# A change to a kernel

A Trainium2 kernel in Tile. Each change is traced through the code before it is run; then its result is given, and at the end why.

## The inputs

From the reference program:

~~~python
kernel_name = 'mk_recurrent_d1_jaxref_r8_b58ba0'
_drawn_inputs = setup_inputs
def setup_inputs(seed: int=0):
    np.random.seed(seed)
    _w = jnp.asarray
    def _L0_attn_setup():
        import jax, jax.numpy as jnp
        import numpy as np
        EMBED_DIM = 256
        NUM_HEADS = 32
        HEAD_DIM = EMBED_DIM // NUM_HEADS
        BATCH = 2
        SEQ_LEN = 256
        key = jax.random.key(seed)
        ks = jax.random.split(key, 5)
        scale = 1.0 / np.sqrt(EMBED_DIM)
        x = jax.random.normal(ks[0], (BATCH, SEQ_LEN, EMBED_DIM), dtype=jnp.float32)
        Wq = jax.random.normal(ks[1], (EMBED_DIM, EMBED_DIM), dtype=jnp.float32) * scale
        Wk = jax.random.normal(ks[2], (EMBED_DIM, EMBED_DIM), dtype=jnp.float32) * scale
        Wv = jax.random.normal(ks[3], (EMBED_DIM, EMBED_DIM), dtype=jnp.float32) * scale
        Wo = jax.random.normal(ks[4], (EMBED_DIM, EMBED_DIM), dtype=jnp.float32) * scale
        return {'x': x, 'Wq': Wq, 'Wk': Wk, 'Wv': Wv, 'Wo': Wo}
    _L0_attn_in = _L0_attn_setup()
    def _L0_ffn_setup():
        import jax, jax.numpy as jnp
        import numpy as np
        N_GROUP = 8
        TOPK_GROUP = 3
        TOP_K = 6
        ROUTED_SCALE = 1.0
        key = jax.random.key(seed)
        ks = jax.random.split(key, 8)
        B, S, H, I, E = (2, 256, 256, 128, 32)
        SI = 2 * I
        s = 0.02
        return {'hidden_states': jax.random.normal(ks[0], (B, S, H), jnp.float32), 'gate_weight': jax.random.normal(ks[1], (E, H), jnp.float32) * s, 'w1': jax.random.normal(ks[2], (E, I, H), jnp.float32) * s, 'w2': jax.random.normal(ks[3], (E, H, I), jnp.float32) * s, 'w3': jax.random.normal(ks[4], (E, I, H), jnp.float32) * s, 'sw1': jax.random.normal(ks[5], (SI, H), jnp.float32) * s, 'sw2': jax.random.normal(ks[6], (H, SI), jnp.float32) * s, 'sw3': jax.random.normal(ks[7], (SI, H), jnp.float32) * s}
    _L0_ffn_in = _L0_ffn_setup()
    _d = {'L0_attn_x': _L0_attn_in['x'], 'L0_attn_Wq': _L0_attn_in['Wq'], 'L0_attn_Wk': _L0_attn_in['Wk'], 'L0_attn_Wv': _L0_attn_in['Wv'], 'L0_attn_Wo': _L0_attn_in['Wo'], 'L0_ffn_gate_weight': _L0_ffn_in['gate_weight'], 'L0_ffn_w1': _L0_ffn_in['w1'], 'L0_ffn_w2': _L0_ffn_in['w2'], 'L0_ffn_w3': _L0_ffn_in['w3'], 'L0_ffn_sw1': _L0_ffn_in['sw1'], 'L0_ffn_sw2': _L0_ffn_in['sw2'], 'L0_ffn_sw3': _L0_ffn_in['sw3']}
    _x0 = _d['L0_attn_x']
    _d['L0_attn_x'] = jax.random.normal(jax.random.fold_in(jax.random.key(seed), 1), (8, 512, 256), dtype=_x0.dtype)
    del _x0
    return _d
def setup_inputs(seed=0):
    import zlib
    import numpy as np
    out = dict(_drawn_inputs(seed))
    spreads = {}
    factors = {'L0_attn_Wq': 7.196,
     'L0_attn_Wk': 7.267,
     'L0_attn_Wv': 7.167,
     'L0_attn_Wo': 7.189,
     'L0_ffn_gate_weight': 8.0,
     'L0_ffn_w1': 8.0,
     'L0_ffn_w2': 8.0,
     'L0_ffn_w3': 8.0,
     'L0_ffn_sw1': 7.606,
     'L0_ffn_sw2': 7.551,
     'L0_ffn_sw3': 7.53}
    for name, (base, spread) in spreads.items():
        noise = np.random.default_rng([zlib.crc32(name.encode()), seed]).standard_normal(out[name].shape)
        drawn = base * np.exp(spread * noise) if base else spread * noise
        out[name] = jnp.asarray(drawn.astype(out[name].dtype))
    for name, factor in factors.items():
        out[name] = (out[name] * factor).astype(out[name].dtype)
    return out
~~~

## The kernel

This version passes the check below.

~~~python
import itertools
import math
from contextlib import ExitStack
import concourse.bass as bass
import concourse.tile as tile
from concourse import mybir
from concourse._compat import with_exitstack
from concourse.bass import ds
from concourse.masks import make_identity
F32 = mybir.dt.float32
F16 = mybir.dt.float16
I32 = mybir.dt.int32
AF = mybir.ActivationFunctionType
ALU = mybir.AluOpType
AX = mybir.AxisListType
PSUM = bass.MemoryType.PSUM
MARKS = {}
PROXY = lambda e: e
def mark(i, label):
    MARKS[i.ins.name] = label
    return i
DRAM = bass.MemoryType.DRAM
P = 128
H = 256
T = 4096
NE = 32
NG = 8
K = 6
GT = 4
NGRP = T // (P * GT)
BLOCKS = [1, 1, 2, 2, 1, 1]
CAPS = [128, 128, 256, 256, 128, 128]
LOW = [48, 48, 128, 128, 48, 48]
SIZE = [128, 256, 256]
BUF = [0, 1, 2, 1, 0, 2]
LIVE = 5
NDVE = 2
PLAN = """
x0 s n0 x1 z0 r0 n1@0 x2 W4@0 z1 r1 n2@0 W8@0 A g0 x3 r2 n3 g1 z2 z3 W20 B u16 L
r3 g2 u16 x4 g3 n4 a0 r4 c0 u2 c0 u2 c0 u2 c0 u2 g4 a1 x5 n5 r5 c1 u2 c1 u2 c1 u2 c1 u2 g5 u16
a2 c2 u2 c2 u2 c2 u2 c2 u2 a3 x6 n6 r6 c3 u2 c3 u2 c3 u2 c3 u2 g6 x7 n7 r7 g7 u16
a4 c4 u2 c4 u2 c4 u2 c4 u2 a5 c5 u2 c5 u2 c5 u2 c5 u2 u99 a6 a7
"""
NGT = 8
BIG = 262144.0
NEG = -1.0e30
LOWEST = -3.0e38
MARK = 3.0e38
WS = 16.0
IWS = 1.0 / 16.0
HS = 1.0 / 256.0
GS = 0.25
SM = 16.0 / math.sqrt(8.0)
TRIPLE = ((0, 0), (0, 1), (1, 0))
@with_exitstack
def moe_attention_kernel(ctx: ExitStack, tc: tile.TileContext, x, gate, wall, sw13, sw2, aw, out):
    nc = tc.nc
    V, A, G, PE, SP = map(PROXY, (nc.vector, nc.scalar, nc.gpsimd, nc.tensor, nc.sync))
    NB = len(BLOCKS)
    first = [sum(BLOCKS[:b]) for b in range(NB)]
    const = ctx.enter_context(tc.tile_pool(name="const", bufs=1))
    dram = ctx.enter_context(tc.tile_pool(name="dram", bufs=1, space=DRAM))
    def ct(shape, dtype, name):
        return const.tile(shape, dtype, tag=name, name=name)
    ident = ct([P, P], F16, "ident")
    tri = ct([P, P], F16, "tri")
    ones = ct([P, P], F16, "ones")
    mhalf = ct([P, 2], F32, "mhalf")
    base = ct([P, NB, NE], F16, "base")
    lim = ct([P, NB, NE], F16, "lim")
    flag = ct([P, NB], F32, "flag")
    gw = ct([P, 2, 2, NE], F16, "gw")
    AW = ct([P, 2, 4, 2, H], F16, "AW")
    Wh = [ct([P, 2, 768], F16, f"W{e}") for e in range(NE)]
    SW = ct([P, 2, 1024], F16, "SW")
    SW2 = ct([P, 2, 512], F16, "SW2")
    wk = ct([P, NGRP, GT, K], F32, "wk")
    gidx = ct([P, NGRP, GT, K], I32, "gidx")
    gdat = ct([P, GT, 16], F32, "gdat")
    edat = ct([P, GT, 34], F32, "edat")
    xs = [dram.tile([NE * n, 512], F16, name=f"xs{i}") for i, n in enumerate(SIZE)]
    xs = [xs[i] for i in BUF]
    ys = [dram.tile([NE * CAPS[b], H], F32, name=f"ys{b}") for b in range(NB)]
    comb = dram.tile([NGRP, P, GT, NE], F32, name="comb")
    psA = ctx.enter_context(tc.tile_pool(name="psA", bufs=2, space=PSUM))
    psY = ctx.enter_context(tc.tile_pool(name="psY", bufs=2, space=PSUM))
    psB = ctx.enter_context(tc.tile_pool(name="psB", bufs=4, space=PSUM))
    def bg(shape, dtype, name):
        return psB.tile(shape, dtype, tag="bg", name=name)
    main = ExitStack()
    moe = main.enter_context(tc.tile_pool(name="moe", bufs=2))
    live = main.enter_context(tc.tile_pool(name="live", bufs=LIVE))
    ep = main.enter_context(tc.tile_pool(name="ep", bufs=2))
    rp = main.enter_context(tc.tile_pool(name="route", bufs=1))
    start = ExitStack()
    wp = start.enter_context(tc.tile_pool(name="start", bufs=3))
    make_identity(nc, ident)
    V.memset(ones, 1.0)
    V.memset(tri, 1.0)
    G.affine_select(out=tri, in_=tri, compare_op=ALU.is_gt, fill=0.0, base=0, pattern=[[1, P]], channel_multiplier=-1)
    V.memset(mhalf, -0.5)
    V.memset(flag, 0.0)
    V.memset(gdat, LOWEST)
    V.memset(edat, LOWEST)
    bi = rp.tile([P, NE], I32, name="bi")
    G.iota(bi, pattern=[[1, NE]], base=0, channel_multiplier=0)
    for b in range(NB):
        V.tensor_scalar(base[:, b, :], bi, CAPS[b] / P, None, ALU.mult)
        V.tensor_scalar(lim[:, b, :], bi, 1.0, float(CAPS[b]), ALU.add, ALU.mult)
    zero = Wh[NE - 1][:, 1, :512]
    V.memset(zero, 0.0)
    def split(hi, lo, src, scale):
        A.activation(hi, src, AF.Copy, scale=scale)
        V.scalar_tensor_tensor(lo, src, scale, hi, ALU.mult, ALU.subtract)
    def zero_rows(b, eng, e0=0):
        n = CAPS[b] - LOW[b]
        v = xs[b][: NE * CAPS[b], :].rearrange("(e r) f -> r e f", e=NE)
        for q in range(e0, NE, 4):
            mark(eng.dma_start(v[LOW[b] :, q : q + 4, :], zero[:n].unsqueeze(1).to_broadcast([n, 4, 512])), f"Z{b}")
    def load_small():
        g32 = wp.tile([P, 2, NE], F32, tag="wst", name="g32")
        SP.dma_start(g32, gate)
        split(gw[:, 0], gw[:, 1], g32, WS)
    XS, xnT, M = {}, {}, {}
    def raw(g):
        return xnT[g].rearrange("p a b -> p (a b)").bitcast(F32).rearrange("p (t h) -> p t h", t=GT)
    def norm(g):
        xsg = ep.tile([P, GT, 512], F16, tag="XS", name=f"XS{g}", bufs=3)
        XS[g] = xsg
        xt = raw(g)
        mv = rp.tile([P, GT, 2], F32, tag="mv", name="mv", bufs=2)
        rs = rp.tile([P, GT], F32, tag="rs", name="rs", bufs=2)
        nb = rp.tile([P, GT], F32, tag="nb", name="nb", bufs=2)
        for h in range(2) if g == 0 else [None]:
            ts = range(GT) if h is None else range(h * 2, h * 2 + 2)
            part = slice(ts[0], ts[-1] + 1)
            for t in ts:
                st = rp.tile([P, 6], F32, tag="st", name="st", bufs=2)
                mark(V.bn_stats(st, xt[:, t, :]), f"N{g}")
                V.bn_aggr(mv[:, t, :], st)
            V.tensor_scalar(rs[:, part], mv[:, part, 1], 1e-5, None, ALU.add)
            if h is None:
                inverse_root(rs)
            else:
                G.tensor_tensor(rs[:, part], rs[:, part], mhalf, ALU.pow)
            V.scalar_tensor_tensor(nb[:, part], mv[:, part, 0], -1.0, rs[:, part], ALU.mult, ALU.mult)
            for t in ts:
                A.activation(xsg[:, t, :H], xt[:, t, :], AF.Identity, bias=nb[:, t : t + 1], scale=rs[:, t : t + 1])
                xn = rp.tile([P, H], F32, tag="xn", name="xn", bufs=2)
                if g < NDVE:
                    V.tensor_scalar(xn, xt[:, t, :], rs[:, t : t + 1], nb[:, t : t + 1], ALU.mult, ALU.add)
                else:
                    A.activation(xn, xt[:, t, :], AF.Identity, bias=nb[:, t : t + 1], scale=rs[:, t : t + 1])
                V.tensor_tensor(xsg[:, t, H:], xn, xsg[:, t, :H], ALU.subtract)
    def inverse_root(v):
        y = rp.tile([P, GT], F32, tag="iy", name="iy")
        a = rp.tile([P, GT], F32, tag="ia", name="ia")
        bits = y.bitcast(I32)
        V.tensor_scalar(bits, v.bitcast(I32), 1, None, ALU.logical_shift_right)
        V.tensor_scalar(bits, bits, -1.0, float(0x5F3759DF), ALU.mult, ALU.add)
        for i in range(3):
            V.tensor_tensor(a, y, y, ALU.mult)
            V.scalar_tensor_tensor(a, a, -0.5, v, ALU.mult, ALU.mult)
            V.scalar_tensor_tensor(v if i == 2 else y, a, 1.5, y, ALU.add, ALU.mult)
    def load_x(g, n):
        xnT[g] = live.tile([P, 4, 512], F16, tag="xnT", name=f"xnT{g}")
        xt = raw(g)
        for t in range(0, GT, n):
            r = (g * GT + t) * P
            mark(SP.dma_start(xt[:, t : t + n, :], x[r : r + n * P, :].rearrange("(t p) h -> p t h", p=P)), f"X{g}")
    SEL = {}
    def route(b, g):
        gi = g - first[b]
        xsg = XS[g]
        for h in range(2):
            tp = bg([P, 4, 256], F16, f"tp{g}_{h}")
            for t in range(2):
                for c in range(4):
                    PE.transpose(tp[:, c, t * P : t * P + P], xsg[:, h * 2 + t, c * P : c * P + P], ident)
            moved = A.copy(xnT[g][:, :, h * 256 : h * 256 + 256], tp)
        lp = bg([P, GT, NE], F32, f"lp{g}")
        for t in range(GT):
            n = 0
            for c in range(2):
                for xh, wh in TRIPLE:
                    PE.matmul(lp[:, t, :], xnT[g][:, xh * 2 + c, t * P : t * P + P], gw[:, wh, c, :], start=(n == 0), stop=(n == 5))
                    n += 1
        V.tensor_reduce(gdat[:, :, :NG], lp.rearrange("p t (g i) -> p t g i", g=NG), AX.X, ALU.max)
        m8 = rp.tile([P, GT, 8], F32, tag="m8", name="m8")
        gsel = rp.tile([P, GT, 16], F32, tag="sel", name="gsel")
        nmx = ep.tile([P, GT], F32, tag="nmx", name="nmx", bufs=LIVE)
        lg = ep.tile([P, GT, NE], F32, tag="lg", name="lg", bufs=LIVE)
        A.copy(lg, lp)
        for t in range(GT):
            V.max(m8[:, t, :], gdat[:, t, :NG])
        V.tensor_scalar(nmx, m8[:, :, 0], -IWS, None, ALU.mult)
        V.memset(m8[:, :, 3:], LOWEST)
        for t in range(GT):
            V.match_replace(gsel[:, t, :], m8[:, t, :], gdat[:, t, :], MARK)
        pen = rp.tile([P, GT, NG], F32, tag="pen", name="pen")
        V.tensor_scalar(pen, gsel[:, :, :NG], 1e38, NEG, ALU.is_lt, ALU.mult)
        V.tensor_tensor(
            edat[:, :, :NE].rearrange("p t (g i) -> p t g i", g=NG),
            lp.rearrange("p t (g i) -> p t g i", g=NG),
            pen.unsqueeze(3).to_broadcast([P, GT, NG, NE // NG]),
            ALU.add,
        )
        e8 = rp.tile([P, GT, 8], F32, tag="e8", name="e8")
        esel = rp.tile([P, GT, 34], F32, tag="sel", name="esel")
        for t in range(GT):
            V.max(e8[:, t, :], edat[:, t, :NE])
        V.memset(e8[:, :, K:], LOWEST)
        for t in range(GT):
            V.match_replace(esel[:, t, :], e8[:, t, :], edat[:, t, :], MARK)
        S = ep.tile([P, GT, NE], F16, tag="S", name=f"S{g}", bufs=LIVE)
        SEL[g] = S
        V.tensor_scalar(S, esel[:, :, :NE], 1e38, None, ALU.is_gt)
        rk = bg([P, GT, NE], F32, f"rk{g}")
        done = [base[:, b, :]] + [SEL[q][:, t, :] for q in range(first[b], g) for t in range(GT)]
        for t in range(GT):
            PE.matmul(rk[:, t, :], tri, S[:, t, :], start=True, stop=False)
            for n, s in enumerate(done):
                PE.matmul(rk[:, t, :], ones, s, start=False, stop=(n == len(done) - 1))
            done.append(S[:, t, :])
        cap = CAPS[b]
        pos = ep.tile([P, GT, NE], F32, tag="pos", name="pos", bufs=LIVE)
        V.scalar_tensor_tensor(pos, rk, 1.0, S, ALU.add, ALU.mult)
        beyond = rp.tile([P, GT, NE], F32, tag="sel", name="beyond")
        V.tensor_tensor(beyond, pos, lim[:, b, :].unsqueeze(1).to_broadcast([P, GT, NE]), ALU.is_gt)
        V.scalar_tensor_tensor(pos, beyond, BIG, pos, ALU.mult, ALU.add)
        p8 = ep.tile([P, GT, 8], F32, tag="p8", name="p8", bufs=LIVE)
        for t in range(GT):
            mark(V.max(p8[:, t, :], pos[:, t, :]), f"R{g}")
        six = ep.tile([P, GT, K], I32, tag="six", name=f"six{g}")
        V.tensor_scalar(six, p8[:, :, :K], -1.0, None, ALU.add)
        ANCHOR[g] = moved.ins, V.tensor_scalar(gidx[:, g], p8[:, :, :K], -1.0, float(NE * cap - 1), ALU.add, ALU.min).ins
        scat = []
        for t in range(GT):
            for k in range(K):
                i = G.indirect_dma_start(
                    out=xs[b][:], out_offset=bass.IndirectOffsetOnAxis(ap=six[:, t, k : k + 1], axis=0),
                    in_=xsg[:, t, :], in_offset=None, bounds_check=NE * cap - 1, oob_is_err=False,
                )
                scat.append(mark(i, f'S{g}'))
        for n, i in enumerate(scat):
            for q in SCAT.setdefault(b, []) + scat[:n]:
                tc.declare_no_dep(i.ins, q.ins, reason="each scatter writes rows of its own")
        SCAT[b] += scat
        if gi == BLOCKS[b] - 1:
            cn = bg([P, NE], F32, f"cn{b}")
            todo = [(SEL[q], t) for q in range(first[b], g + 1) for t in range(GT)]
            for n, (s, t) in enumerate(todo):
                PE.matmul(cn, ones, s[:, t, :], start=(n == 0), stop=(n == len(todo) - 1))
            V.tensor_reduce(flag[:, b : b + 1], cn, AX.X, ALU.max)
            V.tensor_scalar(flag[:, b : b + 1], flag[:, b : b + 1], float(cap), None, ALU.is_gt)
        WEIGH[g] = lg, nmx, S, pos, p8
    def weigh_exp(g, after):
        lg, nmx, S, pos, p8 = WEIGH[g]
        z = rp.tile([P, GT], F32, tag="z", name="z", bufs=2)
        with tc.issue_after(after):
            for t in range(GT):
                A.activation(lg[:, t, :], lg[:, t, :], AF.Exp, bias=nmx[:, t : t + 1], scale=IWS, accum_out=z[:, t : t + 1])
        WEIGH[g] = lg, z, S, pos, p8
    def weigh(g):
        ex, z, S, pos, p8 = WEIGH.pop(g)
        zs = rp.tile([P, GT], F32, tag="zs", name="zs")
        V.tensor_tensor(ex, ex, S, ALU.mult)
        V.tensor_reduce(zs, ex, AX.X, ALU.add)
        V.scalar_tensor_tensor(z, z, 1e-20, zs, ALU.mult, ALU.add)
        V.reciprocal(z, z)
        V.tensor_tensor(ex, ex, z.unsqueeze(2).to_broadcast([P, GT, NE]), ALU.mult)
        SP.dma_start(comb[g], ex)
        for t in range(GT):
            eq = rp.tile([P, K, NE], F32, tag="eq", name="eq")
            V.tensor_tensor(
                eq, pos[:, t, :].unsqueeze(1).to_broadcast([P, K, NE]), p8[:, t, :K].unsqueeze(2).to_broadcast([P, K, NE]), ALU.is_equal
            )
            V.tensor_tensor(eq, eq, ex[:, t, :].unsqueeze(1).to_broadcast([P, K, NE]), ALU.mult)
            V.tensor_reduce(wk[:, g, t, :], eq, AX.X, ALU.add)
    SCAT, WEIGH, ANCHOR = {}, {}, {}
    XL = {}
    WL = {}
    def attention_weights():
        for i in range(4):
            t32 = wp.tile([P, 2, H], F32, tag="wst", name=f"aw{i}")
            SP.dma_start(t32, aw[:, i])
            split(AW[:, 0, i], AW[:, 1, i], t32, 1.0)
    def shared_weights():
        for i in range(2):
            t32 = wp.tile([P, 512], F32, tag="wst", name=f"sw{i}")
            SP.dma_start(t32, sw13[:, i])
            split(SW[:, 0, i * 512 : i * 512 + 512], SW[:, 1, i * 512 : i * 512 + 512], t32, WS)
        t32 = wp.tile([P, 512], F32, tag="wst", name="sw2")
        SP.dma_start(t32, sw2)
        split(SW2[:, 0], SW2[:, 1], t32, WS)
    def expert_weights(e):
        w32 = wp.tile([P, 768], F32, tag="wst", name=f"w{e}")
        WL[e] = mark(SP.dma_start(w32, wall[:, e]), f'W')
        split(Wh[e][:, 0], Wh[e][:, 1], w32, WS)
    def product(dst, lhs, rhs):
        for m in range(2):
            n = 0
            for c in range(2):
                for a, b in TRIPLE:
                    PE.matmul(dst[:, m, :], lhs(a, c, m), rhs(b, c), start=(n == 0), stop=(n == 5))
                    n += 1
    def gram(g):
        M[g] = live.tile([P, 2, 2, H], F16, tag="M", name=f"M{g}")
        xsg = XS[g]
        ps = bg([P, 2, H], F32, f"G{g}")
        for m in range(2):
            n = 0
            for t in range(GT):
                for a, b in TRIPLE:
                    PE.matmul(ps[:, m, :], xsg[:, t, a * H + m * P : a * H + m * P + P], xsg[:, t, b * H : b * H + H], start=(n == 0), stop=(n == 11))
                    n += 1
        split(M[g][:, 0], M[g][:, 1], ps, GS)
    def attention(g):
        gm = M[g]
        def hl(name):
            return ep.tile([P, 2, 2, H], F16, tag="hl", name=name, bufs=1)
        ps = bg([P, 2, H], F32, f"T{g}")
        product(ps, lambda a, c, m: gm[:, a, c, m * P : m * P + P], lambda b, c: AW[:, b, 1, c, :])
        t1 = hl("t1")
        split(t1[:, 0], t1[:, 1], ps, GS)
        ps = bg([P, 2, H], F32, f"S{g}")
        product(ps, lambda a, c, m: AW[:, a, 0, c, m * P : m * P + P], lambda b, c: t1[:, b, c, :])
        mx = rp.tile([P, 2], F32, tag="mx", name="mx")
        mark(V.tensor_reduce(mx, ps, AX.X, ALU.max), f'A{g}')
        V.tensor_scalar(mx, mx, -SM, None, ALU.mult)
        sm = rp.tile([P, 2], F32, tag="sm", name="sm")
        for m in range(2):
            last = A.activation(ps[:, m, :], ps[:, m, :], AF.Exp, bias=mx[:, m : m + 1], scale=SM, accum_out=sm[:, m : m + 1])
        weigh_exp(g, last.ins)
        V.reciprocal(sm, sm)
        am = hl("am")
        for m in range(2):
            A.activation(am[:, 0, m, :], ps[:, m, :], AF.Copy, scale=sm[:, m : m + 1])
            V.scalar_tensor_tensor(am[:, 1, m, :], ps[:, m, :], sm[:, m : m + 1], am[:, 0, m, :], ALU.mult, ALU.subtract)
        ps = bg([P, 2, H], F32, f"U{g}")
        product(ps, lambda a, c, m: am[:, a, c, m * P : m * P + P], lambda b, c: AW[:, b, 3, c, :])
        um = hl("um")
        split(um[:, 0], um[:, 1], ps, 1.0)
        ps = bg([P, 2, H], F32, f"M{g}")
        product(ps, lambda a, c, m: AW[:, a, 2, c, m * P : m * P + P], lambda b, c: um[:, b, c, :])
        split(M[g][:, 0], M[g][:, 1], ps, 1.0)
    def layer1(ps1, ps3, w, xt):
        for m, ps in ((0, ps1), (1, ps3)):
            i = 0
            for c in range(2):
                for a, b in TRIPLE:
                    PE.matmul(ps, w(a, c, m), xt(b, c), start=(i == 0), stop=(i == 5))
                    i += 1
    def gated(pool, ps1, ps3, n, hi, lo, tag, bufs):
        s = pool.tile([P, n], F32, tag=tag, name="s", bufs=bufs)
        A.activation(s, ps1, AF.Silu, scale=IWS)
        h = pool.tile([P, n], F32, tag=tag, name="h", bufs=bufs)
        V.scalar_tensor_tensor(h, ps3, HS, s, ALU.mult, ALU.mult)
        A.copy(hi, h)
        V.tensor_tensor(lo, h, hi, ALU.subtract)
    def unit(b, u):
        cap = CAPS[b]
        ws = [Wh[(u * 256 + j * P) // cap] for j in range(2)]
        rows = slice(u * 256, u * 256 + 256)
        xt = moe.tile([P, 4, 256], F16, tag="xt", name=f"xt{b}_{u}", bufs=3)
        mark(SP.dma_start_transpose(out=xt[:], in_=xs[b][rows, :]), f"T{b}")
        ps = psA.tile([P, 2, 256], F32, tag="a", name=f"a{b}_{u}")
        for o in range(0, 256, cap):
            w = ws[o // P]
            layer1(
                ps[:, 0, o : o + cap], ps[:, 1, o : o + cap],
                lambda a, c, m: w[:, a, c * 256 + m * P : c * 256 + m * P + P],
                lambda a, c: xt[:, a * 2 + c, o : o + cap],
            )
        hh = moe.tile([P, 2, 256], F16, tag="hh", name="hh")
        gated(moe, ps[:, 0, :], ps[:, 1, :], 256, hh[:, 0, :], hh[:, 1, :], "m", 4)
        py = psY.tile([P, 2, H], F32, tag="y", name=f"y{b}_{u}")
        for j in range(2):
            for n, (a, q) in enumerate(TRIPLE):
                PE.matmul(py[:, j, :], hh[:, a, j * P : j * P + P], ws[j][:, q, 512:], start=(n == 0), stop=(n == 2))
        yt = moe.tile([P, 2, H], F32, tag="yt", name="yt")
        mark(A.copy(yt, py), f"Y{b}")
        SP.dma_start(ys[b][rows, :].rearrange("(j p) h -> p j h", p=P), yt)
    def shared(pool, xt, name):
        sh = pool.tile([P, 2, 2, 512], F16, tag="sh", name=f"sh{name}", bufs=1)
        for j in range(2):
            p1 = bg([P, 512], F32, f"s1{name}_{j}")
            p3 = bg([P, 512], F32, f"s3{name}_{j}")
            layer1(p1, p3, lambda a, c, m: SW[:, a, c * 512 + m * 256 + j * P : c * 512 + m * 256 + j * P + P], lambda a, c: xt[:, a * 2 + c, :])
            gated(pool, p1, p3, 512, sh[:, j, 0, :], sh[:, j, 1, :], "g", 2)
        return sh
    def outer(ps, xt, sh, m, t):
        n = 0
        for j in range(2):
            for a, q in TRIPLE:
                PE.matmul(ps[:, 0, :], sh[:, j, a, t * P : t * P + P], SW2[:, q, j * H : j * H + H], start=(n == 0), stop=(n == 5))
                n += 1
        n = 0
        for c in range(2):
            for a, q in TRIPLE:
                PE.matmul(ps[:, 1, :], xt[:, a * 2 + c, t * P : t * P + P], m[:, q, c, :], start=(n == 0), stop=(n == 5))
                n += 1
    def combine(b, g):
        sh = shared(late, xnT[g], f"c{g}")
        for t in range(GT):
            r = (g * GT + t) * P
            xr = late.tile([P, H], F32, tag="xr", name=f"xr{g}_{t}", bufs=3)
            SP.dma_start(xr, x[r : r + P, :])
            gt = []
            for k in range(K):
                gk = late.tile([P, H], F32, tag="gt", name=f"gt{g}_{t}_{k}", bufs=NGT)
                mark(G.indirect_dma_start(
                    out=gk[:], out_offset=None, in_=ys[b][:],
                    in_offset=bass.IndirectOffsetOnAxis(ap=gidx[:, g, t, k : k + 1], axis=0),
                ), f"G{g}")
                gt.append(gk)
            ps = bg([P, 2, H], F32, f"o{g}_{t}")
            outer(ps, xnT[g], sh, M[g], t)
            acc = late.tile([P, H], F32, tag="acc", name="acc", bufs=2)
            prev = ps[:, 0, :]
            for k in range(K):
                V.scalar_tensor_tensor(acc, gt[k], wk[:, g, t, k : k + 1], prev, ALU.mult, ALU.add)
                prev = acc
            finish(acc, ps, xr)
            SP.dma_start(out[r : r + P, :], xr)
            yield
    def finish(acc, ps, xr):
        A.activation(acc, acc, AF.Silu)
        V.tensor_tensor(acc, acc, ps[:, 1, :], ALU.mult)
        V.tensor_tensor(xr, acc, xr, ALU.add)
    of = [b for b in range(NB) for _ in range(BLOCKS[b])]
    work = iter([(b, u) for b in range(NB) for u in range(NE * CAPS[b] // 256)])
    experts = iter(range(NE))
    open_ = {}
    late = None
    def emit(what, n):
        nonlocal late
        if what == "x":
            load_x(n, 1 if n == 0 else 2 if n == 1 else 4)
        elif what == "s":
            load_small()
        elif what == "n":
            norm(n)
        elif what == "z":
            zero_rows(n, SP, NE // 2 if n == 3 else 0)
        elif what == "r":
            route(of[n], n)
        elif what == "k":
            weigh(n)
        elif what == "g":
            gram(n)
        elif what == "a":
            attention(n)
            weigh(n)
        elif what == "W":
            for e in itertools.islice(experts, n):
                expert_weights(e)
        elif what == "A":
            attention_weights()
        elif what == "B":
            shared_weights()
        elif what == "L":
            start.close()
            late = main.enter_context(tc.tile_pool(name="late", bufs=2))
        elif what == "u":
            for b, u in itertools.islice(work, n):
                unit(b, u)
        elif what == "c":
            if n not in open_:
                open_[n] = combine(of[n], n)
            next(open_[n])
    for step in PLAN.split():
        step, _, behind = step.partition("@")
        with ExitStack() as st:
            if behind:
                for i in ANCHOR[int(behind)]:
                    st.enter_context(tc.issue_after(i))
            emit(step[0], int(step[1:] or 0))
    for b, u in work:
        unit(b, u)
    for g in range(NGRP):
        for _ in open_.pop(g, None) or combine(of[g], g):
            pass
    main.close()
_INS = ["x", "gate", "wall", "sw13", "sw2", "aw"]
def kernel(**inputs):
    import numpy as _np
    import concourse.bacc as _bacc
    import concourse.tile as _tile
    from concourse import mybir as _mybir
    from concourse.bass_utils import run_bass_kernel_spmd as _run
    g = {k: _np.asarray(v) for k, v in inputs.items()}
    x = _np.ascontiguousarray(g["L0_attn_x"]).reshape(T, H)
    def chunks(w):
        return w.reshape(2, P, -1).transpose(1, 0, 2)
    gate = chunks(g["L0_ffn_gate_weight"].T)
    w1 = g["L0_ffn_w1"].transpose(2, 0, 1).reshape(2, P, NE, P)
    w3 = g["L0_ffn_w3"].transpose(2, 0, 1).reshape(2, P, NE, P)
    w13 = _np.stack([w1, w3], axis=0).transpose(2, 3, 1, 0, 4).reshape(P, NE, 512)
    w2 = g["L0_ffn_w2"].transpose(2, 0, 1)
    wall = _np.concatenate([w13, w2], axis=2)
    s1, s3 = chunks(g["L0_ffn_sw1"].T), chunks(g["L0_ffn_sw3"].T)
    sw13 = _np.concatenate([s1, s3], axis=2)
    sw2 = chunks(g["L0_ffn_sw2"].T).reshape(P, 512)
    aw = _np.stack([chunks(g["L0_attn_Wq"]), chunks(g["L0_attn_Wk"]), chunks(g["L0_attn_Wv"].T), chunks(g["L0_attn_Wo"])], axis=1)
    data = dict(x=x, gate=gate, wall=wall, sw13=sw13, sw2=sw2, aw=aw)
    nc = _bacc.Bacc("TRN2", target_bir_lowering=False, num_devices=1)
    arrays, args = {}, []
    for name in _INS:
        a = _np.ascontiguousarray(data[name])
        arrays[f"in_{name}"] = a
        args.append(nc.dram_tensor(f"in_{name}", a.shape, _mybir.dt.from_np(a.dtype), kind="ExternalInput").ap())
    o = nc.dram_tensor("out_0", (T, H), F32, kind="ExternalOutput").ap()
    with _tile.TileContext(nc, schedule_with_timeline_sim=True) as tc:
        moe_attention_kernel(tc, *args, o)
    r = _run(nc, [arrays], core_ids=[0])
    return r.results[0]["out_0"].reshape(8, 512, H)
~~~

## The check

Each version is built for the chip and then run in the instruction-level simulator with its race detector on. The run must end, and the outputs must be finite and agree with the reference within bounds. A version can fail by a data race, a semaphore race, a deadlock, NaN or inf, wrong values, a read of memory that it has not written, or a refusal by the build. The simulator fills memory that was never written with NaN and refuses most reads of bytes that still belong to an earlier tile. Tile gives a tile its slot at its first write; tiles of one tag take their slots in the order in which the code first writes them, while other ready work may be reordered; a deadlock over slots is found when the kernel is built.

## Change 1, to the kernel above

~~~diff
--- before.py
+++ after.py
@@ -37,11 +37,14 @@
 NDVE = 2
 PLAN = """
 x0 s n0 x1 z0 r0 n1@0 x2 W4@0 z1 r1 n2@0 W8@0 A g0 x3 r2 n3 g1 z2 z3 W20 B u16 L
-r3 g2 u16 x4 g3 n4 a0 r4 c0 u2 c0 u2 c0 u2 c0 u2 g4 a1 x5 n5 r5 c1 u2 c1 u2 c1 u2 c1 u2 g5 u16
-a2 c2 u2 c2 u2 c2 u2 c2 u2 a3 x6 n6 r6 c3 u2 c3 u2 c3 u2 c3 u2 g6 x7 n7 r7 g7 u16
-a4 c4 u2 c4 u2 c4 u2 c4 u2 a5 c5 u2 c5 u2 c5 u2 c5 u2 u99 a6 a7
+r3 g2 u16 x4 g3 n4 a0 k0 r4 c0 u2 c0 u2 c0 u2 c0 u2 g4 a1 k1 x5 n5 r5 c1 u2 c1 u2 c1 u2 c1 u2 g5 u16
+a2 c2 u2 c2 u2 c2 u2 c2 u2 a3 k3 x6 n6 r6 c3 u2 c3 u2 c3 u2 c3 u2 g6 x7 n7 r7 g7 u16
+a4 c4 u2 c4 u2 c4 u2 c4 u2 a5 k5 c5 u2 c5 u2 c5 u2 c5 u2 u99 a6 k6 a7 k7
 """
 NGT = 8
+NSH = 1
+NPA = 2
+NPY = 2
 BIG = 262144.0
 NEG = -1.0e30
 LOWEST = -3.0e38
@@ -82,9 +85,9 @@
     xs = [xs[i] for i in BUF]
     ys = [dram.tile([NE * CAPS[b], H], F32, name=f"ys{b}") for b in range(NB)]
     comb = dram.tile([NGRP, P, GT, NE], F32, name="comb")
-    psA = ctx.enter_context(tc.tile_pool(name="psA", bufs=2, space=PSUM))
-    psY = ctx.enter_context(tc.tile_pool(name="psY", bufs=2, space=PSUM))
-    psB = ctx.enter_context(tc.tile_pool(name="psB", bufs=4, space=PSUM))
+    psA = ctx.enter_context(tc.tile_pool(name="psA", bufs=NPA, space=PSUM))
+    psY = ctx.enter_context(tc.tile_pool(name="psY", bufs=NPY, space=PSUM))
+    psB = ctx.enter_context(tc.tile_pool(name="psB", bufs=8 - NPA - NPY, space=PSUM))
     def bg(shape, dtype, name):
         return psB.tile(shape, dtype, tag="bg", name=name)
     main = ExitStack()
@@ -107,13 +110,14 @@
     for b in range(NB):
         V.tensor_scalar(base[:, b, :], bi, CAPS[b] / P, None, ALU.mult)
         V.tensor_scalar(lim[:, b, :], bi, 1.0, float(CAPS[b]), ALU.add, ALU.mult)
-    zero = Wh[NE - 1][:, 1, :512]
-    V.memset(zero, 0.0)
+    ZERO = Wh[NE - 1][:, 1, :512]
+    V.memset(ZERO, 0.0)
     def split(hi, lo, src, scale):
         A.activation(hi, src, AF.Copy, scale=scale)
         V.scalar_tensor_tensor(lo, src, scale, hi, ALU.mult, ALU.subtract)
     def zero_rows(b, eng, e0=0):
         n = CAPS[b] - LOW[b]
+        zero = ZERO
         v = xs[b][: NE * CAPS[b], :].rearrange("(e r) f -> r e f", e=NE)
         for q in range(e0, NE, 4):
             mark(eng.dma_start(v[LOW[b] :, q : q + 4, :], zero[:n].unsqueeze(1).to_broadcast([n, 4, 512])), f"Z{b}")
@@ -278,7 +282,7 @@
             V.tensor_tensor(eq, eq, ex[:, t, :].unsqueeze(1).to_broadcast([P, K, NE]), ALU.mult)
             V.tensor_reduce(wk[:, g, t, :], eq, AX.X, ALU.add)
     SCAT, WEIGH, ANCHOR = {}, {}, {}
-    XL = {}
+    SH = {}
     WL = {}
     def attention_weights():
         for i in range(4):
@@ -382,7 +386,7 @@
         mark(A.copy(yt, py), f"Y{b}")
         SP.dma_start(ys[b][rows, :].rearrange("(j p) h -> p j h", p=P), yt)
     def shared(pool, xt, name):
-        sh = pool.tile([P, 2, 2, 512], F16, tag="sh", name=f"sh{name}", bufs=1)
+        sh = pool.tile([P, 2, 2, 512], F16, tag="sh", name=f"sh{name}", bufs=NSH)
         for j in range(2):
             p1 = bg([P, 512], F32, f"s1{name}_{j}")
             p3 = bg([P, 512], F32, f"s3{name}_{j}")
@@ -401,7 +405,7 @@
                 PE.matmul(ps[:, 1, :], xt[:, a * 2 + c, t * P : t * P + P], m[:, q, c, :], start=(n == 0), stop=(n == 5))
                 n += 1
     def combine(b, g):
-        sh = shared(late, xnT[g], f"c{g}")
+        sh = SH.get(g) or shared(late, xnT[g], f"c{g}")
         for t in range(GT):
             r = (g * GT + t) * P
             xr = late.tile([P, H], F32, tag="xr", name=f"xr{g}_{t}", bufs=3)
@@ -445,13 +449,14 @@
             zero_rows(n, SP, NE // 2 if n == 3 else 0)
         elif what == "r":
             route(of[n], n)
-        elif what == "k":
-            weigh(n)
         elif what == "g":
             gram(n)
         elif what == "a":
             attention(n)
+        elif what == "k":
             weigh(n)
+        elif what == "h":
+            SH[n] = shared(late, xnT[n], f"c{n}")
         elif what == "W":
             for e in itertools.islice(experts, n):
                 expert_weights(e)
@@ -478,6 +483,9 @@
             emit(step[0], int(step[1:] or 0))
     for b, u in work:
         unit(b, u)
+    for g in list(WEIGH):
+        if len(WEIGH[g][1].shape) and g in WEIGH:
+            weigh(g)
     for g in range(NGRP):
         for _ in open_.pop(g, None) or combine(of[g], g):
             pass
~~~

### Trace

1. The diff, in order:
 - PLAN gains `k0 k1 k3 k5 k6 k7`. No `k2` or `k4` is printed, since the lines starting `a2 c2` and `a4 c4` keep their heads.
 - `NSH`, `NPA`, `NPY` are new constants, with values 1, 2, 2.
 - The PSUM pools take their `bufs` from those constants.
 - `zero` becomes `ZERO`, with a local alias in `zero_rows`.
 - `XL` becomes `SH`; tag `sh` takes `bufs=NSH`; `combine` tries `SH.get(g)` first.
 - In `emit`, step `a` loses its `weigh(n)`, `k` moves below it, and `h` is new.
 - After the unit loop, `for g in list(WEIGH)` calls `weigh(g)` for whatever is left. This touches `wk`, `comb`, and tags `z`, `zs`, `eq`, `lg`, `S`, `pos`, `p8`.

2. PSUM: `psA` 2, `psY` 2 and `psB` 8 - 2 - 2 = 4. Each tile is at most [P, 2, 256] F32 = 2048 bytes, one bank, so 8 banks are in use as before. Nothing changes.

3. `ZERO = Wh[NE - 1][:, 1, :512]` is the same slice, with the same memset; `zero = ZERO` inside `zero_rows` restores the name used by `zero[:n]`. The last zeroing step `z3` precedes `W20` in PLAN, so expert 31's weights overwrite the slice after those reads in program order, and Tile tracks that dependency. Closed.

4. `sh = SH.get(g) or shared(...)`: PLAN has no `h` step, so `SH` stays empty, `get` gives None and `shared` runs as before, with `bufs=1`. No tile truth value is ever taken. Closed.

5. Python dispatch of `weigh`. `route(g)` puts a 5-tuple in `WEIGH[g]`, `weigh_exp` replaces its `nmx` by `z`, and `weigh` pops it. By hand:
 - `a0 k0`: `weigh(0)` runs after `attention(0)`, as before.
 - `a1 k1`: the same.
 - `a2 c2`: `weigh_exp(2)` runs, but `weigh(2)` does not.
 - `a3 k3`: normal.
 - `a4 c4`: `weigh(4)` does not run.
 - `a5 k5`, `a6 k6`, `a7 k7`: normal.
 After PLAN, `WEIGH` holds keys 2 and 4. The new loop calls `weigh(2)`, then `weigh(4)`. The guard `len(WEIGH[g][1].shape)` sees [128, 4], length 2, so it is true. No Python error, and every group is weighed once.

6. Question: does `c2` read `wk[:, 2]` before anything writes it? `combine(2)` emits `V.scalar_tensor_tensor(acc, gt[k], wk[:, g, t, k : k + 1], prev, ...)` with g = 2 right after `a2`. The only writer of `wk[:, 2]` is `V.tensor_reduce(wk[:, g, t, :], eq, ...)` in `weigh(2)`, which now comes after the unit loop. No memset covers `wk`. In program order the read therefore comes first, and Tile orders the later write behind it as a write after read. These bytes are unwritten when read. `c4` does the same with `wk[:, 4]`. This is a certain fault if the kernel gets as far as the simulator.

7. Question: does the delay hold slots that other tiles need? In `weigh_exp`, `z = rp.tile([P, GT], F32, tag="z", name="z", bufs=2)` is first written by the Exp's `accum_out=z[:, t : t + 1]`. Its last accessor is in `weigh(g)`, the multiply by `z.unsqueeze(2)`. The tag has two slots:
 - z0: slot taken at `a0`, freed after `k0`.
 - z1: taken, freed after `k1`.
 - z2: taken at `a2`; its last accessor is in the trailing `weigh(2)`.
 - z3: takes the other slot at `a3`, freed after `k3`.
 - z4: takes the slot z3 left, if slots come from a free pool; its last accessor is in the trailing `weigh(4)`. If slots were taken in rotation, z4 would already wait for z2.
 - z5: first written in `attention(5)`, with both slots held by z2 and z4.
 So the Exp of group 5 waits for `weigh(2)` or `weigh(4)`.

8. Question: can the trailing `weigh(2)` be pulled forward to release z2? Its inputs are ready early: `ex`, `S`, `pos` and `p8` of group 2. Its first multiply writes `ex` in place and needs no slot. Next comes `zs = rp.tile([P, GT], F32, tag="zs", ...)`, in pool `route` with `bufs=1`, first written by `V.tensor_reduce(zs, ex, AX.X, ALU.add)`. Tiles of one tag are first written in code order, and the order of `zs` is now groups 0, 1, 3, 5, 6, 7, 2, 4. Group 2's `zs` must follow group 5's. Group 5's reduction reads `ex` of group 5, the `lg` tile that the Exp with `accum_out=z` writes. That Exp waits for a `z` slot.

9. The cycle is then: Exp(5) needs a `z` slot; a `z` slot needs the multiply by `z.unsqueeze(2)` in `weigh(2)` or `weigh(4)`; both need their `zs`; those come after `zs` of group 5; that needs Exp(5). No reordering of ready work breaks it, as every link is a slot, the first-write order of a tag or a data dependency. `weigh(4)` is later still in the `zs` order, so it does not help.

10. Would the cycle be avoided if z2 were released early? The release of a tile depends on all its accessors, and `V.scalar_tensor_tensor(z, z, 1e-20, zs, ...)`, `V.reciprocal(z, z)` and the broadcast multiply are all in the trailing call. z2 stays held.

11. Remaining tags, briefly. `lg`, `S`, `pos` and `p8` have five slots. With groups 2 and 4 held, route 7 in rotation would need group 2's slot and stall too; with a free pool group 3's slot is free after `k3`. `hl`, `mx` and `sm` are untouched. `eq` has one slot, in the same code order as `zs`, which adds a second link to the cycle. The `comb[g]` DMA goes out late for groups 2 and 4, but no printed line reads `comb`.

12. Weighing: two faults are certain. The read of unwritten `wk[:, 2]` and `wk[:, 4]` would show in the simulator. The slot cycle over `z` and `zs` needs no data and is met when the build schedules the kernel, before any simulated read. The forecast is a deadlock at the build, at group 5's `z` at the latest, with the unwritten `wk` as the fault behind it.

Verdict before the run: it deadlocks (chance of passing: 2 in 100).

### Result

The version deadlocked.

~~~text
DeadlockException: Deadlock detected!
Tile eq_8023 (needed by I-8024, InstTensorTensor from kernel.py::279) is waiting for a slot of tag 'eq' (without tag= or offset=, a tile's tag is its name) of pool 'route' (bufs=1); all of that tag's slots are held by eq_8019.
Tile z_7970 (needed by I-7971, InstActivation from kernel.py::266) is waiting for a slot of tag 'z' (without tag= or offset=, a tile's tag is its name) of pool 'route' (bufs=2); all of that tag's slots are held by z_5095, z_7300.
Tile gt5_1_2_8224 (needed by I-8227, InstDMACopy from kernel.py::416) is waiting for a slot of tag 'gt' of pool 'late' (bufs=8); all of that tag's slots are held by gt5_0_0_8078, gt5_0_1_8082, gt5_0_2_8086, gt5_0_3_8090, gt5_0_4_8094, gt5_0_5_8098, gt5_1_0_8216, gt5_1_1_8220.
Tile xr5_3_8490 (needed by I-8491, InstDMACopy from kernel.py::412) is waiting for a slot of tag 'xr' of pool 'late' (bufs=3); all of that tag's slots are held by xr5_0_8076, xr5_1_8214, xr5_2_8352.
Tile T6_9332 (needed by I-9333, InstMatmult from kernel.py::309) is waiting for a slot of tag 'bg' of pool 'psB' (bufs=4); all of that tag's slots are held by o5_0_8102, o5_1_8240, o5_2_8378, o5_3_8516.
If the tiles on a line above must be live at the same time, raise bufs= for their tag or give some of them another tag.
  line 522, in kernel: with _tile.TileContext(nc, schedule_with_timeline_sim=True) as tc:
~~~

## Trying a fix

Steps 7 to 9 found it: z_7970 is group 5's, and z_5095 and z_7300 are those of groups 2 and 4, whose weighing trails. PLAN must supply `k2` and `k4` before `c2` and `c4`, which also cures step 6's unwritten `wk`.

~~~diff
--- before.py
+++ after.py
@@ -39,6 +39,6 @@
 x0 s n0 x1 z0 r0 n1@0 x2 W4@0 z1 r1 n2@0 W8@0 A g0 x3 r2 n3 g1 z2 z3 W20 B u16 L
 r3 g2 u16 x4 g3 n4 a0 k0 r4 c0 u2 c0 u2 c0 u2 c0 u2 g4 a1 k1 x5 n5 r5 c1 u2 c1 u2 c1 u2 c1 u2 g5 u16
-a2 c2 u2 c2 u2 c2 u2 c2 u2 a3 k3 x6 n6 r6 c3 u2 c3 u2 c3 u2 c3 u2 g6 x7 n7 r7 g7 u16
-a4 c4 u2 c4 u2 c4 u2 c4 u2 a5 k5 c5 u2 c5 u2 c5 u2 c5 u2 u99 a6 k6 a7 k7
+a2 k2 c2 u2 c2 u2 c2 u2 c2 u2 a3 k3 x6 n6 r6 c3 u2 c3 u2 c3 u2 c3 u2 g6 x7 n7 r7 g7 u16
+a4 k4 c4 u2 c4 u2 c4 u2 c4 u2 a5 k5 c5 u2 c5 u2 c5 u2 c5 u2 u99 a6 k6 a7 k7
 """
 NGT = 8
~~~

Every `a` is now followed at once by its `k`, so `weigh` runs in the order 0 to 7, and each `z` is released before the tag needs it again. `wk` is written before each `combine` reads it. `WEIGH` and `SH` are empty at the trailing code, and the PSUM banks still total 8. The emitted instruction order equals that of the passing kernel, so little risk remains. Chance of passing: 97 in 100.

The patched version passed the check.

The run confirms the added `k2` and `k4`: the patched version builds and passes, though it was not run on a chip. The patch cures the fault and gives up nothing that the change set out to do. "PLAN must supply" is too strong, since restoring `weigh(n)` in step `a` and dropping the new `k` steps would also serve. The early read of `wk` was never run, so that it would have failed rests on the code.

## Why change 1 failed

The rule that decides the case is that tiles of one tag are first written in code order, so a delayed `weigh` also moves its group's `zs`, a one-slot tag, behind those of later groups. The message does not name `zs`; that link comes from the code. Before the change step `a` called `weigh(n)` itself, so each `z` was released before another attention step needed its slot.

On a chip. The build stops while the instructions are being ordered, so no program exists and nothing reaches a chip.

The trace in hindsight. The forecast was right. Steps 7 to 9 decided it: two `z` slots, both held, and group 5's `zs` ordered before group 2's.

Step 11 is false in "which adds a second link to the cycle". In `weigh`, the last access to `z` is the multiply by `z.unsqueeze(2)`, before any `eq` is written, so releasing `z` needs no `eq`. The `eq` line of the message is a consequence: the `is_equal` reads only `pos` and `p8`, so group 5's first `eq` takes the slot, and the multiply after it waits for `ex`.

The result settles step 7's doubt: group 4's `z` got a slot while group 2's still held one, as with a free pool. It also fits step 11's free-pool branch, since no `lg`, `S`, `pos` or `p8` tile is listed as waiting.

Step 6's early read of `wk` was not run. The patched version lacks it, since `k2` and `k4` precede `c2` and `c4`.

To carry over. When a step of a printed schedule is split in two, check off the second half for every index, then count which slots the missing ones hold and whether their delayed release stands, in the first-write order of any tag, behind a tile that needs such a slot.
